# A change to a kernel

A Trainium2 kernel in raw Bass. Each change is traced through the code before it is run; then its result is given, and at the end why.

## The inputs

From the reference program:

~~~python
kernel_name = 'mk_lm_tower_d1_tok_ids256_r4_93c154'
~~~

The reference program's inputs, by name, type and shape:

~~~text
x: int32 [16, 1024]
L0_tok_W1: float32 [64, 128]
L0_tok_b1: float32 [128]
L0_tok_ln_g: float32 [128]
L0_tok_ln_b: float32 [128]
L0_tok_W2: float32 [128, 64]
L0_tok_b2: float32 [64]
L0_ffn_route_id: int32 [64]
L0_ffn_Wi: float32 [128, 64]
L0_ffn_bi: float32 [128]
L0_ffn_Wr: float32 [2, 16, 128, 128]
L0_ffn_br: float32 [2, 16, 128]
L0_ffn_Ws: float32 [2, 1, 128, 128]
L0_ffn_bs: float32 [2, 1, 128]
L0_ffn_Wo: float32 [64, 128]
L0_ffn_bo: float32 [64]
~~~

## The kernel

This version passes the check below. Parts that the changes do not touch are left out, as marked.

~~~python
import math
from contextlib import ExitStack
import concourse.bass as bass
from concourse import mybir
ALU = mybir.AluOpType
ACT = mybir.ActivationFunctionType
AX = mybir.AxisListType
F32 = mybir.dt.float32
F16 = mybir.dt.float16
BF16 = mybir.dt.bfloat16
I32 = mybir.dt.int32
F32R = mybir.dt.float32r
B, T, D, H = 16, 1024, 64, 128
P = 128
NT = T // P
HALF = T // 2
NG = 4
GROUP = T // NG
E = 16
EROW = 2 * H + 2
CHUNK = 4
TABLE_STEPS = 2 + 3 + 4 * (E // CHUNK)
PARTS = 2
ROWS = 2 * PARTS * PARTS
EPS = 1e-5
TINY = 1e-30
PREP_FOLD = 5
GW_STEPS = 1 + 4 + 2 + 2
PREP_VAR = 18
PREP_PARTS = 25
ENTRY = 4 * H + 2
WI_SCALE = 64.0
Y_SCALE = 1024.0
def tower(nc, x, w1, b1, ln_g, ln_b_col, w2, b2x2, route, wi_t, bi, experts, shared, wo_t, box2, row_mask, out):
    ctx = ExitStack()
    with ctx:
        def sb(name, shape, dt=F32):
            return ctx.enter_context(nc.sbuf_tensor(name, shape, dt))
        def sem(name):
            return ctx.enter_context(nc.semaphore(name))
        def next_place():
            return -(-nc.sbuf_base // 32) * 32
        select_at = next_place()
        stage = sb("stage", [P, E * EROW])
        wsel = nc.alloc_sbuf_tensor_at("wsel", [P, 2, NG, ENTRY], F32R, offset=select_at)
        shared_at = next_place()
        sb("shared_place", [P, B * T], BF16)
        def at(name, shape, dt, offset):
            return nc.alloc_sbuf_tensor_at(name, shape, dt, offset=shared_at + offset)
        mlp_x = at("mlp_x", [P, B // 2, HALF], F16, 0)
        h1 = at("h1", [P, T], F32, 0)
        h1_hi = at("h1_hi", [P, T], F32R, 4 * T)
        h1_lo = at("h1_lo", [P, T], F32R, 8 * T)
        h2 = at("h2", [P, T], F32, 12 * T)
        h2_hi = at("h2_hi", [P, T], F32R, 16 * T)
        h2_lo = at("h2_lo", [P, T], F32R, 20 * T)
        h3 = at("h3", [P, T], F32, 24 * T)
        h1_end = at("h1_end", [P, T], F32, 4 * T)
        h2_end = at("h2_end", [P, T], F32, 8 * T)
        h3_end = at("h3_end", [P, T], F32, 28 * T)
        ident = sb("ident", [P, P])
        ident16 = sb("ident16", [P, P], F16)
        ones = sb("ones", [D, P])
# ... lines 64 to 74 left out
        mask_sb = sb("mask_sb", [1, 2 * PARTS, ROWS])
        mask16 = sb("mask16", [1, 2 * PARTS, P], F16)
        shared_sb = sb("shared_sb", [P, 1, EROW])
        table = sb("table", [P, E + 1, ENTRY], F32R)
        route_i = sb("route_i", [1, B * NG], I32)
        route_f = sb("route_f", [1, 3, B * NG])
        route_e = sb("route_e", [1, B * NG], I32)
# ... lines 82 to 84 left out
        prep = [probs_at + 4 * 4 * T]
        def early(name, shape, dt=F32):
            place = nc.alloc_sbuf_tensor_at(name, shape, dt, offset=prep[0])
            prep[0] += 4 * math.prod(shape[1:])
            assert prep[0] <= probs_at + 4 * NT * T
            return place
# ... lines 91 to 102 left out
        h_t = sb("h_t", [P, 2, HALF])
        h_all_at = next_place()
        h_all = sb("h_all", [P, B * NT * D])
        wide = [nc.alloc_sbuf_tensor_at(f"wide{n}", [P, NG, ENTRY], F32, offset=h_all_at + n * 5 * 4 * NT * D)
                for n in range(2)]
        h_sum = sb("h_sum", [P, B * NT])
        xn = sb("xn", [P, 2, NT * D])
# ... lines 110 to 131 left out
        ps_s = ctx.enter_context(nc.psum_tensor("ps_s", [P, 2, T], F32))
        ps_o = ctx.enter_context(nc.psum_tensor("ps_o", [P, HALF], F32))
        ps_a = ctx.enter_context(nc.psum_tensor("ps_a", [P, HALF], F32))
        ps_b = ctx.enter_context(nc.psum_tensor("ps_b", [P, HALF], F32))
        ps_c = ctx.enter_context(nc.psum_tensor("ps_c", [P, HALF], F32))
        hid = (ps_o, ps_a)
        tps = (ps_b, ps_c)
        staging = stage[:, :].rearrange("p (e r) -> p e r", r=EROW)
        scratch = nc.dram_tensor("mlp_rows", [ROWS, B * T], F16, kind="Internal").ap()
        s_load = {k: sem(f"s_load_{k}") for k in ("w1", "rows", "x", "w2", "ln_b", "route", "ffn", "table")}
# ... lines 142 to 162 left out
        LN = ("sum", "cen", "sq", "ssq", "var", "rstd", "norm", "hi", "lo")
# ... lines 164 to 188 left out
        s_h3 = sem("s_h3")
# ... lines 190 to 197 left out
        s_sel = [sem(f"s_sel{i}") for i in range(2)]
        s_store = [sem(f"s_store{i}") for i in range(2)]
        s_wide = [sem(f"s_wide{n}") for n in range(2)]
        s_wide_sum = sem("s_wide_sum")
        END = ("std", "root", "yn_t_dve", "yn_t_act", "h1_act", "h1_dve", "l1", "h2_act", "h2_dve", "l2",
               "h3_act", "h3_dve", "h3_late", "wo", "y", "ytt", "out", "store")
        end = {k: sem(f"s_end_{k}") for k in END}
        block = ctx.enter_context(nc.Block())
        def wait(eng, s, n):
            if not isinstance(n, int) or n > 0:
                eng.wait_ge(s, n)
        def pipeline(eng, turn, first, last, turns):
            def whole(i):
                turn(i, i % 2, lambda d: 0 <= i + d < B)
            for i in range(first):
                whole(i)
            with eng.Fori(0, (last + 1 - first) // 2) as pair:
                turn(pair * 2 + first, first % 2, lambda d: True)
                turn(pair * 2 + (first + 1), (first + 1) % 2, lambda d: True)
            for i in range(last + 1, turns):
                whole(i)
        STEPS = B // 2
        MAIN_LOOP = (4, B - 3, B)
        QUADS = 4
        B1, B2, B3 = B - 1, B - 2, B - 3
        Q1, Q2, Q3 = B1 % 2, B2 % 2, B3 % 2
        def rows(quad):
            return slice(quad * P // QUADS, (quad + 1) * P // QUADS)
        def store_rows(eng, copy):
            eng.dma_start(scratch.rearrange("(c n) (p f) -> c p n f", c=PARTS, f=P)[copy],
                          mr_part[:, :, :, :].rearrange("p n k f -> p (n k) f")).then_inc(s_scratch, 16)
        def load_rows(eng, quads):
            eng.wait_ge(s_scratch, 32)
            eng.wait_ge(s_zero, 1)
            for quad in quads:
                tokens = scratch.rearrange("r (u k t) -> k r u t", k=QUADS, t=HALF)
                eng.dma_start(mlp_x[quad * P // QUADS:(quad + 1) * P // QUADS:P // QUADS // ROWS, :, :], tokens[quad]).then_inc(s_rows, 16)
        def by_place(part):
            return y_turned[:, part, :].rearrange("p (j f d) -> p f j d", f=2, d=D)
        def tiles(ap):
            return ap.rearrange("p (k d) -> p k d", d=D)
        def halves(ap):
            return ap.rearrange("p (j f d) -> p f j d", f=2, d=D)
        def by_half(ap):
            return ap.rearrange("p (f j d) -> p f j d", f=2, d=D)
        def group_bank(banks, g):
            if len(banks) == NG:
                return banks[g][:, 0:GROUP]
            return banks[g // 2][:, (g % 2) * GROUP:(g % 2 + 1) * GROUP]
        BANKS = [ps_s[:, s, f * HALF:(f + 1) * HALF] for s in range(2) for f in range(2)]
        ORDER = (0, 2, 1, 3)
        END1 = {0: BANKS[3], 2: ps_o, 1: BANKS[0], 3: ps_c}
        END2 = {0: ps_a, 2: ps_b, 1: BANKS[2], 3: BANKS[3]}
        END_WO = (ps_o, ps_c)
        END_Y = (ps_a, ps_b)
        def group(g):
            return slice(g * GROUP, (g + 1) * GROUP)
        def side(ap, n):
            return by_half(ap)[:, :, 2 * n:2 * n + 2, :]
        def by_parity(ap):
            return ap[:, :].rearrange("p (j f t) -> p f j t", f=2, t=P)
        def over_d(ap):
            return ap.unsqueeze(2).to_broadcast([P, NT, D])
        def batch(ap, i, n=NT * D):
            return ap[:, bass.ts(i, n)]
        @block.sync
        def _(sp):
# ... lines 265 to 272 left out
            def turned(b, q):
                wait(sp, n1["lo"], b + 1)
                wait(sp, s_score, 8 * (b - 1))
                sp.sem_inc(s_turned, 1)
                sp.dma_start_transpose(hi_lo[:, q, :].rearrange("p (k t) -> p k t", t=P),
                                       hl[:, :, :].rearrange("p k d -> p (k d)")).then_inc(s_hilo[q], 16)
            def swap(b, q):
                sp.wait_ge(s_hilo[q], (b - q) * 8 + 16)
                sp.dma_start(lo_hi[0:D, q, :], hi_lo[D:P, q, :]).then_inc(s_lohi[q], 16)
                sp.dma_start(lo_hi[D:P, q, :], hi_lo[0:D, q, :]).then_inc(s_lohi[q], 16)
            def turned_y(b):
                wait(sp, s_in, 2 * b)
                wait(sp, n2["lo"], b + 1)
                sp.sem_inc(s_turned, 1)
                sp.dma_start_transpose(yn_t[:, :, :].rearrange("p s (j t) -> p (s j) t", t=P),
                                       hl2[:, :, :].rearrange("p s k -> p (s k)")).then_inc(s_ynt, 16)
            def turned_out(b):
                wait(sp, s_out, b)
                wait(sp, s_y_lo, b + 1)
                sp.sem_inc(s_turned, 1)
                sp.dma_start_transpose(y_turned[:, :, :].rearrange("p s (j t) -> p (s j) t", t=P),
                                       y_part[:, :, :].rearrange("p s k -> p (s k)")).then_inc(s_yturned, 16)
            def select(b, q):
                wait(sp, s_h3, 4 * (b - 1))
                for g in range(NG):
                    e = sp.value_load(route_e[0:1, bass.ds(b * NG + g, 1)], min_val=0, max_val=E)
                    sp.dma_start(wsel[:, q, g, :].bitcast(F32), table[:, bass.ds(e, 1), :].bitcast(F32))\
                      .then_inc(s_sel[q], 16)
            def store(b, q):
                wait(sp, s_out, b + 1)
                sp.dma_start(out[bass.ds(b, 1), :, :].rearrange("o (k p) d -> p (o k) d", p=P),
                             tiles(y_out[:, q, :])).then_inc(s_store[q], 16)
            def select_wide(n, b):
                sp.wait_ge(s_out, 5 * n + 5)
                for g in range(NG):
                    e = sp.value_load(route_e[0:1, bass.ds(b * NG + g, 1)], min_val=0, max_val=E)
                    sp.dma_start(wide[n][:, g, :], table[:, bass.ds(e, 1), :].bitcast(F32)).then_inc(s_wide[n], 16)
            for b in range(2):
                turned(b, b)
                swap(b, b)
            sp.wait_ge(s_route, 6)
            def turn(i, q, has):
                if isinstance(i, int) and i == 2:
                    sp.wait_ge(s_table, TABLE_STEPS)
                if has(-2):
                    select(i - 2, q)
                if has(-4):
                    turned_out(i - 4)
                later = has(1) and not (isinstance(i, int) and i == 0)
                if later:
                    turned(i + 1, 1 - q)
                if later:
                    swap(i + 1, 1 - q)
                if isinstance(i, int) and i == B1:
                    select_wide(0, B1)
                if has(-4):
                    store(i - 4, q)
                if isinstance(i, int) and i == B2:
                    select_wide(1, B2)
                if has(-1):
                    turned_y(i - 1)
# ... lines 334 to 346 left out
        def _(pool):
# ... lines 348 to 357 left out
            def step(ins):
                steps[0] += 1
                ins.then_inc(s_gw, 1)
                pool.wait_ge(s_gw, steps[0])
            pool.wait_ge(s_load["rows"], 32)
            pool.dma_start(staging, experts).then_inc(s_load["table"], 16)
            pool.dma_start(shared_sb[:, 0, :], shared).then_inc(s_load["table"], 16)
            pool.memset(mask16[:, :, :], 0.0).then_inc(s_gw, 1)
            steps[0] += 1
# ... lines 367 to 376 left out
            def rstd(n, s, b):
                wait(pool, s["ssq"], b + 1)
                wait(pool, s["norm"], b)
                pool.tensor_tensor(lnstat[:, n, 1, :], lnstat[:, n, 0, :], eps_sb[:, :], ALU.add)\
                    .then_inc(s["var"], 1)
                wait(pool, s["var"], b + 1)
                pool.tensor_tensor(lnstat[:, n, 2, :], lnstat[:, n, 1, :], minus_half[:, :], ALU.pow)\
                    .then_inc(s["rstd"], 1)
            def low(s, x_n, x_hi, x_lo, b):
                wait(pool, s["hi"], b + 1)
                pool.tensor_tensor(x_lo, tiles(x_n), x_hi, ALU.subtract).then_inc(s["lo"], 1)
            def low_x(b, q):
                low(n1, xn[:, q, :], hl[:, :, 0:D], hl[:, :, D:2 * D], b)
            def low_y(b):
                low(n2, yn[:, :], tiles(hl2[:, 0, :]), tiles(hl2[:, 1, :]), b)
            def middle(b, x_m):
                wait(pool, s_mid, b)
                pool.tensor_tensor(mean[:, :], h_sum[:, bass.ts(b, NT)], d_inv[:, :], ALU.mult).then_inc(s_mean, 1)
                wait(pool, s_mean, b + 1)
                pool.tensor_tensor(tiles(x_m), tiles(batch(h_all, b)), over_d(mean[:, :]), ALU.add)\
                    .then_inc(s_mid, 1)
# ... lines 398 to 401 left out
            def add_low(b):
                wait(pool, s_mid, b + 1)
                pool.wait_ge(s_yturned, b * 16 + 16)
                pool.tensor_tensor(by_half(batch(h_all, b)), by_half(batch(h_all, b)), by_place(1), ALU.add)\
                    .then_inc(s_y_added, 1)
            def widen(n):
                pool.wait_ge(s_wide[n], 16 * NG)
                pool.tensor_tensor(wide[n][:, :, 0:2 * H], wide[n][:, :, 0:2 * H], wide[n][:, :, 2 * H:4 * H], ALU.add)\
                    .then_inc(s_wide_sum, 1)
            def turn(i, q, has):
                last = isinstance(i, int) and i == B1
                if last:
                    widen(1)
                if has(1) and not (isinstance(i, int) and i == 0):
                    low_x(i + 1, 1 - q)
                if has(-4):
                    add_low(i - 4)
                if has(-1):
                    rstd(1, n2, i - 1)
                    low_y(i - 1)
                if last:
                    widen(0)
                if has(2):
                    rstd(0, n1, i + 2)
                if has(-1):
                    wait(pool, n2["norm"], i)
                    middle(i - 1, batch(h_all, i - 1))
# ... lines 429 to 432 left out
        def _(pe):
            def keep_awake(n, bank):
                for _ in range(n):
                    pe.matmul(bank, ident16[:, :], ident16[:, :].unsqueeze(1).to_broadcast([P, HALF // P, P]),
                              start=True, stop=True)
            pe.wait_ge(s_load["w1"], 32)
            pe.wait_ge(s_ones, 1)
            pe.matmul(ps_a[:, 0:H], ones[:, :], w1_sb[:, :], start=True, stop=True).then_inc(s_usum, 1)
# ... lines 441 to 500 left out
            def context(i, q, chunks):
                for c in chunks:
                    if c == 0:
                        wait(pe, s_ctx, i)
                    wait(pe, s_exp, 8 * i + c + 1)
                    for f in range(2):
                        m = pe.matmul(ps_o[f * D:(f + 1) * D, :], xn[:, q, c * D:(c + 1) * D],
                                      probs[:, c, f * HALF:(f + 1) * HALF], start=(c == 0), stop=(c == NT - 1))
                    m.then_inc(s_pv, 1)
            def ctx_transposes(b):
                wait(pe, s_ctx, b + 1)
                wait(pe, s_out if isinstance(b, int) and b == B1 else s_y, b - 2)
                for j in range(NT // 2):
                    m = pe.transpose(ps_c[:, j * P:(j + 1) * P], ctx_t[:, j * P:(j + 1) * P], ident[:, :])
                m.then_inc(s_ctxt, 1)
            def yn_transposes(b, bank):
                wait(pe, n2["norm"], b + 1)
                for j in range(NT // 2):
                    m = pe.transpose(bank[:, j * P:(j + 1) * P], yn[:, j * P:(j + 1) * P], ident[:, :])
                m.then_inc(s_ytn, 1)
            def inner(b):
# ... lines 522 to 526 left out
                for n, (t, s) in enumerate(((0, 0), (1, 0), (0, 1))):
                    if n == 2 and isinstance(b, int) and b == B1:
                        pe.wait_ge(n2["lo"], B)
                    for f, bank in enumerate((ps_a, ps_b)):
                        m = pe.matmul(bank[:, :], wi_part[f * D:(f + 1) * D, t, :], yn_t[f * D:(f + 1) * D, s, :],
# ... lines 532 to 534 left out
            def layer(b, q, n, hi_there, lo_there, x_hi, x_lo, done, banks):
                per = len(banks) // 2
                for g in range(NG):
                    wait(pe, hi_there, NG * b + g + 1)
                    o = group_bank(banks, g)
                    hi, lo = (x[:, g * GROUP:(g + 1) * GROUP] for x in (x_hi, x_lo))
                    w_hi, w_lo = (wsel[:, q, g, (2 * t + n) * H:(2 * t + n + 1) * H] for t in range(2))
                    if per == 2:
                        keep_awake(1, ps_c[:, :])
                    if per == 2 and n == 1:
                        wait(pe, s_h2, 4 * b + g + 1)
                    pe.matmul(o, w_hi, hi, start=True, stop=False)
                    pe.matmul(o, w_lo, hi, start=False, stop=False)
                    wait(pe, lo_there, NG * b + g + 1)
                    m = pe.matmul(o, w_hi, lo, start=False, stop=True)
                    if per == 2 or g % 2 == 1:
                        m.then_inc(done, 1)
            def layer1(b, q, banks):
                pe.wait_ge(s_sel[q], (b - q) * 32 + 64)
                layer(b, q, 0, s_h1_hi, s_h1_lo, h1_hi, h1_lo, s_l1, banks)
            def layer2(b, q, banks):
                layer(b, q, 1, s_h2_hi, s_h2_lo, h2_hi, h2_lo, s_l2, banks)
            def outer(b, bank, late=2):
                for f in range(2):
                    wait(pe, s_h3, 4 * b + late * f + 2)
                    m = pe.matmul(bank[f * D:(f + 1) * D, :], wo_sb[:, :], h3[:, f * HALF:(f + 1) * HALF],
                                  start=True, stop=True)
                m.then_inc(s_wo, 1)
            def y_transposes(b, bank):
                wait(pe, s_y, b + 1)
                for j in range(NT // 2):
                    m = pe.transpose(bank[:, j * P:(j + 1) * P], y_t[:, j * P:(j + 1) * P], ident[:, :])
                m.then_inc(s_ytt, 1)
            EARLY, LATE = range(NT // 2), range(NT // 2, NT)
# ... lines 569 to 593 left out
            def turn(i, q, has):
                if isinstance(i, int) and i < 3:
                    filling_turn(i, q)
                    return
                if has(0):
                    scores(i, q, 0)
                if has(-1):
                    context(i - 1, 1 - q, LATE)
                if has(-2):
                    inner(i - 2)
                if has(0):
                    scores(i, q, 1)
                if has(-1):
                    ctx_transposes(i - 1)
                if has(-3):
                    wait(pe, s_h1, 2 * (i - 1))
                    layer2(i - 3, 1 - q, (ps_a, ps_b))
                if has(0):
                    scores(i, q, 2)
                    context(i, q, EARLY)
                if has(-3):
                    wait(pe, s_ctxn, i)
                    outer(i - 3, ps_c)
                if has(0):
                    scores(i, q, 3)
                if isinstance(i, int) and i == B1:
                    y_transposes(B - 4, ps_c)
                if has(-2):
                    wait(pe, s_h3, 4 * (i - 2))
                    layer1(i - 2, q, (ps_a, ps_b))
            pipeline(pe, turn, *MAIN_LOOP)
            bank = BANKS
            def wide_layer(n, layer, g, src, o):
                return pe.matmul(o, wide[n][:, g, layer * H:(layer + 1) * H], src[:, group(g)], start=True, stop=True)
            def second_last(layer, pair, src, o, done):
                for g in (2 * pair, 2 * pair + 1):
                    m = wide_layer(1, layer, g, src, o[:, (g % 2) * GROUP:(g % 2 + 1) * GROUP])
                m.then_inc(done, 1)
            context(B1, Q1, LATE)
            inner(B2)
            ctx_transposes(B1)
            layer2(B3, Q3, bank[0:2])
            pe.wait_ge(s_h1, 2 * B1)
            pe.wait_ge(s_wide_sum, 1)
            second_last(0, 0, h1, ps_a, s_l1)
            second_last(0, 1, h1, ps_b, s_l1)
            outer(B3, bank[2])
            pe.wait_ge(s_h2, NG * B2 + 2)
            second_last(1, 0, h2, bank[3], s_l2)
            pe.wait_ge(n2["norm"], B)
            for j in range(NT // 2):
                m = pe.transpose((ps_o, bank[0])[j // 2][:, (j % 2) * P:(j % 2 + 1) * P], yn[:, j * P:(j + 1) * P], ident[:, :])
                if j % 2 == 1:
                    m.then_inc(s_ytn, 1)
            pe.wait_ge(s_h2, NG * B2 + 4)
            second_last(1, 1, h2, ps_c, s_l2)
            y_transposes(B3, bank[2])
# ... lines 651 to 654 left out
                  .then_inc(s_in, 1)
            pe.wait_ge(end["h3_late"], 2)
            outer(B2, bank[1], late=0)
            pe.wait_ge(s_wide_sum, 2)
            for n, g in enumerate(ORDER):
                pe.wait_ge(end["h1_act"], n // 2 + 1)
                pe.wait_ge(end["h1_dve"], n // 2 + 1)
                wide_layer(0, 0, g, h1_end, END1[g][:, 0:GROUP]).then_inc(end["l1"], 1)
            pe.wait_ge(s_out, B3 + 1)
            for n, g in enumerate(ORDER):
                pe.wait_ge(end["h2_dve" if n % 2 else "h2_act"], n // 2 + 1)
                wide_layer(0, 1, g, h2_end, END2[g][:, 0:GROUP]).then_inc(end["l2"], 1)
            def outer_end(n):
                pe.wait_ge(end["h3_act"], n + 1)
                pe.wait_ge(end["h3_dve"], n + 1)
                for f in range(2):
                    m = pe.matmul(END_WO[n][f * D:(f + 1) * D, 0:GROUP], wo_sb[:, :], h3_end[:, group(2 * f + n)],
                                  start=True, stop=True)
                m.then_inc(end["wo"], 1)
# ... lines 674 to 682 left out
        def _(act):
# ... lines 684 to 723 left out
            def square(s, dst, b):
                wait(act, s["cen"], b + 1)
                wait(act, s["ssq"], b)
                act.activation(dst[:, :], batch(h_all, b), ACT.Square, scale=float(D) ** -0.5).then_inc(s["sq"], 1)
            def exps(i, q, g):
                for c in (2 * g, 2 * g + 1):
                    if c == 0:
                        wait(act, s_rden, i - 1)
                    wait(act, s_score, 8 * i + c + 1)
                    wait(act, s_pv, 8 * (i - 1) + c + 1)
                    act.activation(probs[:, c, :], ps_s[:, c % 2, :], ACT.Exp, scale=float(D) ** -0.5,
                                   accum_out=denom[:, q, c:c + 1]).then_inc(s_exp, 1)
            def inner_relus(b, parities=(0, 1)):
                for f in parities:
                    bank = (ps_a, ps_b)[f]
                    wait(act, s_in, 2 * b + f + 1)
                    wait(act, s_h1_lo, NG * b)
                    act.activation(by_parity(h1)[:, f], bank[:, :].rearrange("p (j t) -> p j t", t=P), ACT.Relu,
                                   bias=bi_sb[:, :], scale=1.0 / WI_SCALE).then_inc(s_h1, 1)
            def relus(b, q, n, dst, src_done, read, per, done, banks):
                for g in range(NG):
                    if len(banks) == NG:
                        wait(act, src_done, 2 * b + g + 1)
                    elif g % 2 == 0:
                        wait(act, src_done, 2 * b + g // 2 + 1)
                    if g == 0:
                        wait(act, read, per * b)
                        act.wait_ge(s_sel[q], (b - q) * 32 + 64)
                    act.activation(dst[:, g * GROUP:(g + 1) * GROUP],
                                   group_bank(banks, g), ACT.Relu,
                                   bias=wsel[:, q, g, 4 * H + n:4 * H + n + 1].bitcast(F32)).then_inc(done, 1)
            def relus1(b, q, banks):
                relus(b, q, 0, h2, s_l1, s_h2_lo, NG, s_h2, banks)
            def relus2(b, q, banks):
                relus(b, q, 1, h3, s_l2, s_wo, 1, s_h3, banks)
            def add_bo(b, bank):
                wait(act, s_wo, b + 1)
                if isinstance(b, int) and b >= B3:
                    wait(act, s_ytt, b - B3 + 1)
                else:
                    wait(act, s_y_lo, b)
                act.activation(y_t[:, :], bank, ACT.Identity, bias=bo_sb[:, :]).then_inc(s_y, 1)
            for u in range(STEPS + 1):
                mlp_step(u)
# ... lines 768 to 771 left out
            def turn(i, q, has):
                begun = isinstance(i, int) and i == 0
                if has(0) and not begun:
                    exps(i, q, 0)
                if has(2) and not begun:
                    square(n1, xsq, i + 2)
                if has(-2):
                    inner_relus(i - 2)
                if has(0):
                    exps(i, q, 1)
                if has(-1):
                    square(n2, ysq, i - 1)
                if has(-3):
                    relus2(i - 3, 1 - q, (ps_a, ps_b))
                if has(0):
                    exps(i, q, 2)
                if has(-3):
                    add_bo(i - 3, ps_c[:, :])
                if has(0):
                    exps(i, q, 3)
                if has(-2):
                    relus1(i - 2, q, (ps_a, ps_b))
            pipeline(act, turn, *MAIN_LOOP)
            bank = BANKS
            act.activation(warm[:, 1:2], eps_sb[:, 0:1], ACT.Sqrt).then_inc(s_warm, 1)
            def relu(dst, src, bias, done):
                act.activation(dst, src, ACT.Relu, bias=bias).then_inc(done, 1)
            def wide_bias(n, layer, g):
                return wide[n][:, g, 4 * H + layer:4 * H + layer + 1]
            inner_relus(B2)
            wait(act, s_wo, B3)
            for g in range(NG):
                if g == 2:
                    square(n2, ysq, B1)
                act.wait_ge(s_l2, 2 * B3 + g // 2 + 1)
                relu(h3[:, group(g)], group_bank(bank[0:2], g), wsel[:, Q3, g, 4 * H + 1:4 * H + 2].bitcast(F32), s_h3)
            act.wait_ge(n2["ssq"], B)
            act.wait_ge(n2["norm"], B1)
            act.activation(lnstat[:, 1, 1, :], lnstat[:, 1, 0, :], ACT.Sqrt, bias=eps_sb[:, 0:1]).then_inc(end["std"], 1)
            act.wait_ge(s_wide_sum, 1)
            act.wait_ge(s_h2_lo, NG * B2)
            for g in range(NG):
                act.wait_ge(s_l1, 2 * B2 + g // 2 + 1)
# ... lines 815 to 820 left out
            for g in range(2):
                relu(h3[:, group(g)], group_bank((bank[3], ps_c), g), wide_bias(1, 1, g), s_h3)
            act.wait_ge(s_in, 2 * B1 + 1)
            for n in range(2):
                act.activation(by_parity(h1_end)[:, 0, n::2], ps_a[:, :].rearrange("p (j t) -> p j t", t=P)[:, n::2], ACT.Relu,
                               bias=bi_sb[:, :]).then_inc(end["h1_act"], 1)
            add_bo(B2, bank[1])
            act.wait_ge(s_wide_sum, 2)
            for n in range(2):
                act.wait_ge(end["l1"], 2 * n + 1)
                relu(h2_end[:, group(n)], END1[n][:, 0:GROUP], wide_bias(0, 0, n), end["h2_act"])
# ... lines 832 to 839 left out
        def _(dve):
            done = [0]
            def step(ins, chained=True):
                done[0] += 1
                ins.then_inc(s_prep, 1)
                if chained:
                    dve.wait_ge(s_prep, done[0])
# ... lines 847 to 883 left out
            assert done[0] == PREP_PARTS, done[0]
            dve.wait_ge(s_load["table"], 32)
            dve.wait_ge(s_ident, 4)
            made = [0]
            def entry(ins, chained=True):
                made[0] += 1
                ins.then_inc(s_table, 1)
                if chained:
                    dve.wait_ge(s_table, made[0])
            hi, lo, bias = (table[:, :, a:z] for a, z in ((0, 2 * H), (2 * H, 4 * H), (4 * H, ENTRY)))
            for n in range(2):
                m = shared_sb[:, 0, n * H:(n + 1) * H]
                entry(dve.tensor_tensor(m, m, ident[:, :], ALU.add))
            w = shared_sb[:, :, 0:2 * H]
            entry(dve.tensor_copy(hi[:, E:E + 1], w))
            entry(dve.tensor_tensor(lo[:, E:E + 1], w, hi[:, E:E + 1].bitcast(F32), ALU.subtract), chained=False)
            entry(dve.tensor_copy(bias[:, E:E + 1].bitcast(F32), shared_sb[:, :, 2 * H:]), chained=False)
            def experts_to_table(n):
                m, e = staging[:, n:n + CHUNK, :], slice(n, n + CHUNK)
                added = shared_sb[:, :, :].to_broadcast([P, CHUNK, EROW])
                entry(dve.tensor_tensor(m, m, added, ALU.add))
                entry(dve.tensor_copy(hi[:, e], m[:, :, 0:2 * H]))
                entry(dve.tensor_tensor(lo[:, e], m[:, :, 0:2 * H], hi[:, e].bitcast(F32), ALU.subtract), chained=False)
                entry(dve.tensor_copy(bias[:, e].bitcast(F32), m[:, :, 2 * H:]), chained=False)
            experts_to_table(0)
            experts_to_table(CHUNK)
            dve.wait_ge(s_load["route"], 16)
            dve.tensor_scalar(route_f[:, 0, :], route_i[:, :], -float(E), None, ALU.add).then_inc(s_route, 1)
            dve.tensor_scalar(route_f[:, 1, :], route_i[:, :], 0.0, None, ALU.is_ge).then_inc(s_route, 1)
            dve.wait_ge(s_route, 2)
            dve.scalar_tensor_tensor(route_f[:, 2, :], route_i[:, :], float(E - 1), route_f[:, 1, :],
                                     ALU.is_le, ALU.mult).then_inc(s_route, 1)
            dve.wait_ge(s_route, 3)
            dve.tensor_tensor(route_f[:, 1, :], route_f[:, 0, :], route_f[:, 2, :], ALU.mult).then_inc(s_route, 1)
            dve.wait_ge(s_route, 4)
            dve.tensor_scalar(route_e[:, :], route_f[:, 1, :], float(E), None, ALU.add).then_inc(s_route, 2)
            dve.wait_ge(s_load["ffn"], 16 * 5)
            dve.tensor_scalar(wi_part[:, 0, :], wi_sb[:, :], WI_SCALE, None, ALU.mult).then_inc(s_wi, 1)
            dve.wait_ge(s_wi, 1)
            dve.scalar_tensor_tensor(wi_part[:, 1, :], wi_sb[:, :], WI_SCALE, wi_part[:, 0, :],
# ... lines 924 to 950 left out
            def centre(b):
                x = tiles(batch(h_all, b))
                total = h_sum[:, bass.ts(b, NT)]
                dve.tensor_reduce(total, x, AX.X, ALU.add).then_inc(n1["sum"], 1)
                wait(dve, n1["sum"], b + 1)
                dve.scalar_tensor_tensor(x, over_d(total), -1.0 / D, x, ALU.mult, ALU.add).then_inc(n1["cen"], 1)
            def squares(n, s, b, x_sq):
                wait(dve, s["sq"], b + 1)
                wait(dve, s["var"], b)
                dve.tensor_reduce(lnstat[:, n, 0, :], tiles(x_sq[:, :]), AX.X, ALU.add).then_inc(s["ssq"], 1)
            def norm(n, s, b, x_n):
                wait(dve, s["rstd"], b + 1)
                dve.tensor_tensor(tiles(x_n), tiles(batch(h_all, b)), over_d(lnstat[:, n, 2, :]), ALU.mult)\
                   .then_inc(s["norm"], 1)
                wait(dve, s["norm"], b + 1)
            def norm_x(b, q):
                norm(0, n1, b, xn[:, q, :])
                if not isinstance(b, int) or b >= 1:
                    dve.wait_ge(s_hilo[1 - q], (b - 1 - (1 - q)) * 8 + 16)
                dve.tensor_copy(hl[:, :, 0:D], tiles(xn[:, q, :])).then_inc(n1["hi"], 1)
            def norm_y(b):
                wait(dve, n2["lo"], b)
                norm(1, n2, b, yn[:, :])
                if not isinstance(b, int) or b >= 1:
                    dve.wait_ge(s_ynt, b * 16)
                dve.tensor_copy(hl2[:, 0, :], yn[:, :]).then_inc(n2["hi"], 1)
            dve.wait_ge(s_load["w2"], 32)
            for u in range(STEPS + 2):
                mlp_step(u)
            dve.wait_ge(s_h, B)
            def high(b, g, n, src, hi, there, per, read, done):
                wait(dve, read, 2 * b)
                wait(dve, there, per * b + (g + n) * per // NG)
                h = slice(g * GROUP, (g + n) * GROUP)
                dve.tensor_copy(hi[:, h], src[:, h]).then_inc(done, n)
            def rest(b, g, n, src, hi, lo, hi_done, done):
                h = slice(g * GROUP, (g + n) * GROUP)
                wait(dve, hi_done, NG * b + g + n)
                dve.tensor_tensor(lo[:, h], src[:, h], hi[:, h].bitcast(F32), ALU.subtract).then_inc(done, n)
            def high1(b, g, n):
                wait(dve, s_h1, 2 * b + 2)
                high(b, g, n, h1, h1_hi, s_h1, 2, s_l1, s_h1_hi)
            def low1(b, g, n):
                rest(b, g, n, h1, h1_hi, h1_lo, s_h1_hi, s_h1_lo)
            def high2(b, g, n):
                high(b, g, n, h2, h2_hi, s_h2, 4, s_l2, s_h2_hi)
            def low2(b, g, n):
                rest(b, g, n, h2, h2_hi, h2_lo, s_h2_hi, s_h2_lo)
            def split_y(b):
                wait(dve, s_y, b + 1)
                wait(dve, s_yturned, b * 16)
                dve.tensor_scalar(y_part[:, 0, :], y_t[:, :], 1.0 / Y_SCALE, None, ALU.mult).then_inc(s_y_hi, 1)
                wait(dve, s_y_hi, b + 1)
                dve.scalar_tensor_tensor(y_part[:, 1, :], y_part[:, 0, :], -Y_SCALE, y_t[:, :], ALU.mult, ALU.add)\
                   .then_inc(s_y_lo, 1)
            def result_turned(b, q):
                wait(dve, s_y_added, b + 1)
                if not isinstance(b, int) or b >= 2:
                    dve.wait_ge(s_store[q], (b - q) * 8)
                for f in range(2):
                    m = dve.scalar_tensor_tensor(by_half(y_out[:, q, :])[:, f], by_place(0)[:, f], Y_SCALE,
                                                 by_half(batch(h_all, b))[:, f], ALU.mult, ALU.add)
                m.then_inc(s_out, 1)
            def result(b, q, bank, x_m):
                wait(dve, s_ytt, b - B + 5)
                wait(dve, s_mid, b + 1)
                dve.wait_ge(s_store[q], (b - q) * 8)
                dve.tensor_tensor(by_half(y_out[:, q, :]), halves(bank), by_half(x_m), ALU.add)\
                   .then_inc(s_out, 1)
            def ctx_out(b):
                wait(dve, s_pv, 8 * (b + 1))
                wait(dve, s_ctxt, b)
                dve.tensor_copy(ctx_t[:, :], ps_o[:, :]).then_inc(s_ctx, 1)
            def attended(b, q):
                wait(dve, s_exp, 8 * (b + 1))
                dve.reciprocal(rdenom[:, :], denom[:, q, :]).then_inc(s_rden, 1)
                wait(dve, s_rden, b + 1)
                wait(dve, s_ctxt, b + 1)
                rd = rdenom[:, :].rearrange("p (f j) -> p f j", f=2).unsqueeze(3).to_broadcast([P, 2, NT // 2, D])
                dve.tensor_tensor(by_half(ctx_n[:, :]), halves(ps_c[:, :]), rd, ALU.mult).then_inc(s_ctxn, 1)
                wait(dve, s_ctxn, b + 1)
                dve.tensor_tensor(batch(h_all, b), batch(h_all, b), ctx_n[:, :], ALU.add).then_inc(n2["cen"], 1)
            def turn(i, q, has):
                if has(-3):
                    for f in range(2):
                        high2(i - 3, 2 * f, 2)
                        low2(i - 3, 2 * f, 2)
                begun = isinstance(i, int) and i == 0
                if begun:
                    experts_to_table(2 * CHUNK)
                    experts_to_table(3 * CHUNK)
                    assert made[0] == TABLE_STEPS, made[0]
                if has(2) and not begun:
                    centre(i + 2)
                if has(-1):
                    ctx_out(i - 1)
                if has(1) and not (isinstance(i, int) and i == 0):
                    norm_x(i + 1, 1 - q)
                if has(-1):
                    attended(i - 1, 1 - q)
                if has(-2):
                    high1(i - 2, 0, 2)
                    low1(i - 2, 0, 2)
                if has(-1):
                    squares(1, n2, i - 1, ysq)
                if has(-2):
                    high1(i - 2, 2, 2)
                    low1(i - 2, 2, 2)
                if has(-4):
                    result_turned(i - 4, q)
                if has(2) and not begun:
                    squares(0, n1, i + 2, xsq)
                if has(-1):
                    norm_y(i - 1)
                if has(-3) and not (isinstance(i, int) and i == B1):
                    split_y(i - 3)
# ... lines 1067 to 1076 left out
            def step_root(ins):
                root[0] += 1
                ins.then_inc(end["root"], 1)
                dve.wait_ge(end["root"], root[0])
# ... lines 1081 to 1084 left out
            step_root(dve.scalar_tensor_tensor(rest3, lnstat[:, 1, 0, :], EPS, half_sq, ALU.add, ALU.mult))
            dve.scalar_tensor_tensor(lnstat[:, 1, 2, :], rest3, 1.5, first, ALU.add, ALU.mult).then_inc(n2["rstd"], 1)
            wait(dve, n2["lo"], B1)
            wait(dve, n2["rstd"], B)
            dve.tensor_tensor(tiles(yn[:, :]), tiles(batch(h_all, B1)), over_d(lnstat[:, 1, 2, :]), ALU.mult)\
               .then_inc(n2["norm"], 1)
            dve.wait_ge(s_ytn, 1)
            dve.tensor_copy(ctx_t[:, 0:2 * P], ps_o[:, 0:2 * P]).then_inc(end["yn_t_dve"], 1)
            def relu(dst, src, bias, done):
                dve.tensor_scalar(dst, src, bias, 0.0, ALU.add, ALU.max).then_inc(done, 1)
            def wide_bias(n, layer, g):
                return wide[n][:, g, 4 * H + layer:4 * H + layer + 1]
            dve.wait_ge(s_wide_sum, 2)
            dve.wait_ge(s_wo, B3 + 1)
            dve.wait_ge(s_l2, 2 * B2 + 2)
            for g in (2, 3):
# ... lines 1101 to 1119 left out
def kernel(x, L0_tok_W1, L0_tok_b1, L0_tok_ln_g, L0_tok_ln_b, L0_tok_W2, L0_tok_b2, L0_ffn_route_id,
# ... lines 1121 to 1124 left out
    def col(v):
        return np.asarray(v).reshape(-1, 1)
# ... lines 1127 to 1152 left out
    for name, a in arrays.items():
        a = np.ascontiguousarray(a)
        given[f"in_{name}"] = a
        args.append(nc.dram_tensor(f"in_{name}", a.shape, mybir.dt.from_np(a.dtype), kind="ExternalInput").ap())
    args.append(nc.dram_tensor("out_h", (B, T, D), F32, kind="ExternalOutput").ap())
# ... lines 1158 to 1161 left out
~~~

## The check

Each version is built for the chip and then run in the instruction-level simulator with its race detector on. The run must end, and the outputs must be finite and agree with the reference within bounds. A version can fail by a data race, a semaphore race, a deadlock, NaN or inf, wrong values, a read of memory that it has not written, or a refusal by the build. The simulator fills memory that was never written with NaN and refuses most reads of bytes that still belong to an earlier tile.

## Change 1, to the kernel above

~~~diff
--- before.py
+++ after.py
@@ -19,7 +19,7 @@
 E = 16
 EROW = 2 * H + 2
 CHUNK = 4
-TABLE_STEPS = 2 + 3 + 4 * (E // CHUNK)
+TABLE_STEPS = 2 + 1 + 4 + 5 * (E // CHUNK)
 PARTS = 2
 ROWS = 2 * PARTS * PARTS
 EPS = 1e-5
@@ -28,7 +28,12 @@
 GW_STEPS = 1 + 4 + 2 + 2
 PREP_VAR = 18
 PREP_PARTS = 25
-ENTRY = 4 * H + 2
+TERMS = 3
+BIAS = TERMS * H
+ENTRY = BIAS + 2
+H_SCALE = 1024.0
+W_SCALE = 64.0
+C_SCALE = W_SCALE / H_SCALE
 WI_SCALE = 64.0
 Y_SCALE = 1024.0
 def tower(nc, x, w1, b1, ln_g, ln_b_col, w2, b2x2, route, wi_t, bi, experts, shared, wo_t, box2, row_mask, out):
@@ -40,24 +45,29 @@
             return ctx.enter_context(nc.semaphore(name))
         def next_place():
             return -(-nc.sbuf_base // 32) * 32
-        select_at = next_place()
-        stage = sb("stage", [P, E * EROW])
-        wsel = nc.alloc_sbuf_tensor_at("wsel", [P, 2, NG, ENTRY], F32R, offset=select_at)
+        stage = sb("stage", [P, (E + 1) * EROW])
         shared_at = next_place()
         sb("shared_place", [P, B * T], BF16)
         def at(name, shape, dt, offset):
             return nc.alloc_sbuf_tensor_at(name, shape, dt, offset=shared_at + offset)
         mlp_x = at("mlp_x", [P, B // 2, HALF], F16, 0)
         h1 = at("h1", [P, T], F32, 0)
-        h1_hi = at("h1_hi", [P, T], F32R, 4 * T)
-        h1_lo = at("h1_lo", [P, T], F32R, 8 * T)
-        h2 = at("h2", [P, T], F32, 12 * T)
-        h2_hi = at("h2_hi", [P, T], F32R, 16 * T)
-        h2_lo = at("h2_lo", [P, T], F32R, 20 * T)
-        h3 = at("h3", [P, T], F32, 24 * T)
+        h1_hi = at("h1_hi", [P, T], F16, 4 * T)
+        h1_lo = at("h1_lo", [P, T], F16, 6 * T)
+        h2 = at("h2", [P, T], F32, 8 * T)
+        h2_hi = at("h2_hi", [P, T], F16, 12 * T)
+        h2_lo = at("h2_lo", [P, T], F16, 14 * T)
+        h3 = at("h3", [P, T], F32, 16 * T)
         h1_end = at("h1_end", [P, T], F32, 4 * T)
-        h2_end = at("h2_end", [P, T], F32, 8 * T)
-        h3_end = at("h3_end", [P, T], F32, 28 * T)
+        h2_end = at("h2_end", [P, T], F32, 20 * T)
+        h3_end = at("h3_end", [P, T], F32, 24 * T)
+        def entries(name, shape):
+            offset = next_place()
+            sb(f"{name}_place", [P, math.prod(shape) * ENTRY])
+            return [nc.alloc_sbuf_tensor_at(f"{name}{dt.name}", [P, *shape, n * ENTRY], dt, offset=offset)
+                    for dt, n in ((F16, 2), (F32, 1))]
+        table, table32 = entries("table", (E + 1,))
+        wsel, wsel32 = entries("wsel", (2, NG))
         ident = sb("ident", [P, P])
         ident16 = sb("ident16", [P, P], F16)
         ones = sb("ones", [D, P])
@@ -75,7 +85,6 @@
         mask_sb = sb("mask_sb", [1, 2 * PARTS, ROWS])
         mask16 = sb("mask16", [1, 2 * PARTS, P], F16)
         shared_sb = sb("shared_sb", [P, 1, EROW])
-        table = sb("table", [P, E + 1, ENTRY], F32R)
         route_i = sb("route_i", [1, B * NG], I32)
         route_f = sb("route_f", [1, 3, B * NG])
         route_e = sb("route_e", [1, B * NG], I32)
@@ -103,7 +112,7 @@
         h_t = sb("h_t", [P, 2, HALF])
         h_all_at = next_place()
         h_all = sb("h_all", [P, B * NT * D])
-        wide = [nc.alloc_sbuf_tensor_at(f"wide{n}", [P, NG, ENTRY], F32, offset=h_all_at + n * 5 * 4 * NT * D)
+        wide = [nc.alloc_sbuf_tensor_at(f"wide{n}", [P, NG, EROW], F32, offset=h_all_at + n * 5 * 4 * NT * D)
                 for n in range(2)]
         h_sum = sb("h_sum", [P, B * NT])
         xn = sb("xn", [P, 2, NT * D])
@@ -198,7 +207,6 @@
         s_sel = [sem(f"s_sel{i}") for i in range(2)]
         s_store = [sem(f"s_store{i}") for i in range(2)]
         s_wide = [sem(f"s_wide{n}") for n in range(2)]
-        s_wide_sum = sem("s_wide_sum")
         END = ("std", "root", "yn_t_dve", "yn_t_act", "h1_act", "h1_dve", "l1", "h2_act", "h2_dve", "l2",
                "h3_act", "h3_dve", "h3_late", "wo", "y", "ytt", "out", "store")
         end = {k: sem(f"s_end_{k}") for k in END}
@@ -296,8 +304,7 @@
                 wait(sp, s_h3, 4 * (b - 1))
                 for g in range(NG):
                     e = sp.value_load(route_e[0:1, bass.ds(b * NG + g, 1)], min_val=0, max_val=E)
-                    sp.dma_start(wsel[:, q, g, :].bitcast(F32), table[:, bass.ds(e, 1), :].bitcast(F32))\
-                      .then_inc(s_sel[q], 16)
+                    sp.dma_start(wsel32[:, q, g, :], table32[:, bass.ds(e, 1), :]).then_inc(s_sel[q], 16)
             def store(b, q):
                 wait(sp, s_out, b + 1)
                 sp.dma_start(out[bass.ds(b, 1), :, :].rearrange("o (k p) d -> p (o k) d", p=P),
@@ -306,7 +313,7 @@
                 sp.wait_ge(s_out, 5 * n + 5)
                 for g in range(NG):
                     e = sp.value_load(route_e[0:1, bass.ds(b * NG + g, 1)], min_val=0, max_val=E)
-                    sp.dma_start(wide[n][:, g, :], table[:, bass.ds(e, 1), :].bitcast(F32)).then_inc(s_wide[n], 16)
+                    sp.dma_start(wide[n][:, g, :], staging[:, bass.ds(e, 1), :]).then_inc(s_wide[n], 16)
             for b in range(2):
                 turned(b, b)
                 swap(b, b)
@@ -360,7 +367,7 @@
                 ins.then_inc(s_gw, 1)
                 pool.wait_ge(s_gw, steps[0])
             pool.wait_ge(s_load["rows"], 32)
-            pool.dma_start(staging, experts).then_inc(s_load["table"], 16)
+            pool.dma_start(staging[:, 0:E], experts).then_inc(s_load["table"], 16)
             pool.dma_start(shared_sb[:, 0, :], shared).then_inc(s_load["table"], 16)
             pool.memset(mask16[:, :, :], 0.0).then_inc(s_gw, 1)
             steps[0] += 1
@@ -404,14 +411,7 @@
                 pool.wait_ge(s_yturned, b * 16 + 16)
                 pool.tensor_tensor(by_half(batch(h_all, b)), by_half(batch(h_all, b)), by_place(1), ALU.add)\
                     .then_inc(s_y_added, 1)
-            def widen(n):
-                pool.wait_ge(s_wide[n], 16 * NG)
-                pool.tensor_tensor(wide[n][:, :, 0:2 * H], wide[n][:, :, 0:2 * H], wide[n][:, :, 2 * H:4 * H], ALU.add)\
-                    .then_inc(s_wide_sum, 1)
             def turn(i, q, has):
-                last = isinstance(i, int) and i == B1
-                if last:
-                    widen(1)
                 if has(1) and not (isinstance(i, int) and i == 0):
                     low_x(i + 1, 1 - q)
                 if has(-4):
@@ -419,8 +419,6 @@
                 if has(-1):
                     rstd(1, n2, i - 1)
                     low_y(i - 1)
-                if last:
-                    widen(0)
                 if has(2):
                     rstd(0, n1, i + 2)
                 if has(-1):
@@ -538,15 +536,15 @@
                     wait(pe, hi_there, NG * b + g + 1)
                     o = group_bank(banks, g)
                     hi, lo = (x[:, g * GROUP:(g + 1) * GROUP] for x in (x_hi, x_lo))
-                    w_hi, w_lo = (wsel[:, q, g, (2 * t + n) * H:(2 * t + n + 1) * H] for t in range(2))
+                    w_hi, w_rest, w_low = (wsel[:, q, g, (2 * t + n) * H:(2 * t + n + 1) * H] for t in range(TERMS))
                     if per == 2:
                         keep_awake(1, ps_c[:, :])
                     if per == 2 and n == 1:
                         wait(pe, s_h2, 4 * b + g + 1)
                     pe.matmul(o, w_hi, hi, start=True, stop=False)
-                    pe.matmul(o, w_lo, hi, start=False, stop=False)
+                    pe.matmul(o, w_rest, hi, start=False, stop=False)
                     wait(pe, lo_there, NG * b + g + 1)
-                    m = pe.matmul(o, w_hi, lo, start=False, stop=True)
+                    m = pe.matmul(o, w_low, lo, start=False, stop=True)
                     if per == 2 or g % 2 == 1:
                         m.then_inc(done, 1)
             def layer1(b, q, banks):
@@ -634,7 +632,7 @@
             ctx_transposes(B1)
             layer2(B3, Q3, bank[0:2])
             pe.wait_ge(s_h1, 2 * B1)
-            pe.wait_ge(s_wide_sum, 1)
+            pe.wait_ge(s_wide[1], 16 * NG)
             second_last(0, 0, h1, ps_a, s_l1)
             second_last(0, 1, h1, ps_b, s_l1)
             outer(B3, bank[2])
@@ -655,7 +653,7 @@
                   .then_inc(s_in, 1)
             pe.wait_ge(end["h3_late"], 2)
             outer(B2, bank[1], late=0)
-            pe.wait_ge(s_wide_sum, 2)
+            pe.wait_ge(s_wide[0], 16 * NG)
             for n, g in enumerate(ORDER):
                 pe.wait_ge(end["h1_act"], n // 2 + 1)
                 pe.wait_ge(end["h1_dve"], n // 2 + 1)
@@ -751,7 +749,7 @@
                         act.wait_ge(s_sel[q], (b - q) * 32 + 64)
                     act.activation(dst[:, g * GROUP:(g + 1) * GROUP],
                                    group_bank(banks, g), ACT.Relu,
-                                   bias=wsel[:, q, g, 4 * H + n:4 * H + n + 1].bitcast(F32)).then_inc(done, 1)
+                                   bias=wsel32[:, q, g, BIAS + n:BIAS + n + 1], scale=1.0 / C_SCALE).then_inc(done, 1)
             def relus1(b, q, banks):
                 relus(b, q, 0, h2, s_l1, s_h2_lo, NG, s_h2, banks)
             def relus2(b, q, banks):
@@ -794,21 +792,21 @@
             pipeline(act, turn, *MAIN_LOOP)
             bank = BANKS
             act.activation(warm[:, 1:2], eps_sb[:, 0:1], ACT.Sqrt).then_inc(s_warm, 1)
-            def relu(dst, src, bias, done):
-                act.activation(dst, src, ACT.Relu, bias=bias).then_inc(done, 1)
+            def relu(dst, src, bias, done, scale=1.0):
+                act.activation(dst, src, ACT.Relu, bias=bias, scale=scale).then_inc(done, 1)
             def wide_bias(n, layer, g):
-                return wide[n][:, g, 4 * H + layer:4 * H + layer + 1]
+                return wide[n][:, g, 2 * H + layer:2 * H + layer + 1]
             inner_relus(B2)
             wait(act, s_wo, B3)
             for g in range(NG):
                 if g == 2:
                     square(n2, ysq, B1)
                 act.wait_ge(s_l2, 2 * B3 + g // 2 + 1)
-                relu(h3[:, group(g)], group_bank(bank[0:2], g), wsel[:, Q3, g, 4 * H + 1:4 * H + 2].bitcast(F32), s_h3)
+                relu(h3[:, group(g)], group_bank(bank[0:2], g), wsel32[:, Q3, g, BIAS + 1:BIAS + 2], s_h3, 1.0 / C_SCALE)
             act.wait_ge(n2["ssq"], B)
             act.wait_ge(n2["norm"], B1)
             act.activation(lnstat[:, 1, 1, :], lnstat[:, 1, 0, :], ACT.Sqrt, bias=eps_sb[:, 0:1]).then_inc(end["std"], 1)
-            act.wait_ge(s_wide_sum, 1)
+            act.wait_ge(s_wide[1], 16 * NG)
             act.wait_ge(s_h2_lo, NG * B2)
             for g in range(NG):
                 act.wait_ge(s_l1, 2 * B2 + g // 2 + 1)
@@ -825,7 +823,7 @@
                 act.activation(by_parity(h1_end)[:, 0, n::2], ps_a[:, :].rearrange("p (j t) -> p j t", t=P)[:, n::2], ACT.Relu,
                                bias=bi_sb[:, :]).then_inc(end["h1_act"], 1)
             add_bo(B2, bank[1])
-            act.wait_ge(s_wide_sum, 2)
+            act.wait_ge(s_wide[0], 16 * NG)
             for n in range(2):
                 act.wait_ge(end["l1"], 2 * n + 1)
                 relu(h2_end[:, group(n)], END1[n][:, 0:GROUP], wide_bias(0, 0, n), end["h2_act"])
@@ -890,21 +888,24 @@
                 ins.then_inc(s_table, 1)
                 if chained:
                     dve.wait_ge(s_table, made[0])
-            hi, lo, bias = (table[:, :, a:z] for a, z in ((0, 2 * H), (2 * H, 4 * H), (4 * H, ENTRY)))
+            scaled, rest_of, low_scale = (table[:, :, 2 * t * H:2 * (t + 1) * H] for t in range(TERMS))
             for n in range(2):
                 m = shared_sb[:, 0, n * H:(n + 1) * H]
                 entry(dve.tensor_tensor(m, m, ident[:, :], ALU.add))
-            w = shared_sb[:, :, 0:2 * H]
-            entry(dve.tensor_copy(hi[:, E:E + 1], w))
-            entry(dve.tensor_tensor(lo[:, E:E + 1], w, hi[:, E:E + 1].bitcast(F32), ALU.subtract), chained=False)
-            entry(dve.tensor_copy(bias[:, E:E + 1].bitcast(F32), shared_sb[:, :, 2 * H:]), chained=False)
+            entry(dve.tensor_copy(staging[:, E:E + 1, :], shared_sb[:, :, :]))
+            def to_entries(e):
+                w = staging[:, e, 0:2 * H]
+                entry(dve.tensor_scalar(scaled[:, e], w, W_SCALE, None, ALU.mult))
+                entry(dve.scalar_tensor_tensor(rest_of[:, e], w, W_SCALE, scaled[:, e], ALU.mult, ALU.subtract),
+                      chained=False)
+                entry(dve.tensor_scalar(low_scale[:, e], w, C_SCALE, None, ALU.mult), chained=False)
+                entry(dve.tensor_copy(table32[:, e, BIAS:ENTRY], staging[:, e, 2 * H:EROW]), chained=False)
             def experts_to_table(n):
                 m, e = staging[:, n:n + CHUNK, :], slice(n, n + CHUNK)
                 added = shared_sb[:, :, :].to_broadcast([P, CHUNK, EROW])
                 entry(dve.tensor_tensor(m, m, added, ALU.add))
-                entry(dve.tensor_copy(hi[:, e], m[:, :, 0:2 * H]))
-                entry(dve.tensor_tensor(lo[:, e], m[:, :, 0:2 * H], hi[:, e].bitcast(F32), ALU.subtract), chained=False)
-                entry(dve.tensor_copy(bias[:, e].bitcast(F32), m[:, :, 2 * H:]), chained=False)
+                to_entries(e)
+            to_entries(slice(E, E + 1))
             experts_to_table(0)
             experts_to_table(CHUNK)
             dve.wait_ge(s_load["route"], 16)
@@ -982,11 +983,11 @@
                 wait(dve, read, 2 * b)
                 wait(dve, there, per * b + (g + n) * per // NG)
                 h = slice(g * GROUP, (g + n) * GROUP)
-                dve.tensor_copy(hi[:, h], src[:, h]).then_inc(done, n)
+                dve.tensor_scalar(hi[:, h], src[:, h], 1.0 / H_SCALE, None, ALU.mult).then_inc(done, n)
             def rest(b, g, n, src, hi, lo, hi_done, done):
                 h = slice(g * GROUP, (g + n) * GROUP)
                 wait(dve, hi_done, NG * b + g + n)
-                dve.tensor_tensor(lo[:, h], src[:, h], hi[:, h].bitcast(F32), ALU.subtract).then_inc(done, n)
+                dve.scalar_tensor_tensor(lo[:, h], hi[:, h], -H_SCALE, src[:, h], ALU.mult, ALU.add).then_inc(done, n)
             def high1(b, g, n):
                 wait(dve, s_h1, 2 * b + 2)
                 high(b, g, n, h1, h1_hi, s_h1, 2, s_l1, s_h1_hi)
@@ -1093,8 +1094,9 @@
             def relu(dst, src, bias, done):
                 dve.tensor_scalar(dst, src, bias, 0.0, ALU.add, ALU.max).then_inc(done, 1)
             def wide_bias(n, layer, g):
-                return wide[n][:, g, 4 * H + layer:4 * H + layer + 1]
-            dve.wait_ge(s_wide_sum, 2)
+                return wide[n][:, g, 2 * H + layer:2 * H + layer + 1]
+            for n in range(2):
+                dve.wait_ge(s_wide[n], 16 * NG)
             dve.wait_ge(s_wo, B3 + 1)
             dve.wait_ge(s_l2, 2 * B2 + 2)
             for g in (2, 3):
~~~

### Trace

1. The hunks in order.
   - `TABLE_STEPS` gets a new formula. `TERMS`, `BIAS`, `H_SCALE`, `W_SCALE` and `C_SCALE` appear, and `ENTRY` falls from 514 to 386 words.
   - `stage` grows to 17 rows. `wsel` leaves the bytes of `stage`. `h1_hi`, `h1_lo`, `h2_hi` and `h2_lo` become F16, and the offsets in `shared_place` move. `entries` makes F16 and F32 views of `table` and `wsel`.
   - `wide` shrinks to `EROW` words per group, and `s_wide_sum` goes.
   - SP: `select` copies `table32` to `wsel32`; `select_wide` copies `staging`.
   - Pool: experts land in `staging[:, 0:E]`; `widen` and its two calls go.
   - PE: `layer` uses three weight terms; the tail waits on `s_wide`.
   - ACT: scale `1/C_SCALE`, bias at `BIAS`, waits on `s_wide`.
   - DVE: the table is built by `to_entries`; `high` and `rest` are scaled; the tail waits on both `s_wide`.

2. Does the step count match? Two additions on `shared_sb` and one copy to `staging[:, E:E + 1, :]` make 3. `to_entries(slice(E, E + 1))` adds 4, giving 7. Each `experts_to_table` makes 1 + 4, and four calls give 20. The total is 27. `TABLE_STEPS` = 2 + 1 + 4 + 20 = 27. The assertion holds and SP's wait at turn 2 is reachable.

3. Are the entry hazards on DVE covered? The Trainium skill's VectorE page says the drain does not make a same-engine read-after-write safe. The copy to row E is chained, so `scaled` reads it after the wait. `scaled` is chained, so `rest_of` reads finished bytes. The three unchained writes go to disjoint columns, and their inputs are not overwritten: the next chunk adds into other `staging` rows. The chunk addition is chained before its own reads. All three of these read-after-write dependencies have a wait.

4. Is every byte of an entry written before `select` reads it? F16 columns 0..767 come from three terms of 256, which is 1536 bytes. F32 words 384 and 385 are the bias, bytes 1536..1543. An F16 row has 772 elements, 1544 bytes, equal to 386 words. Rows 0..15 come from four chunks and row 16 from the shared entry. SP passes `sp.wait_ge(s_table, TABLE_STEPS)` before the first `select`, so no unwritten byte is copied.

5. Is `staging` whole for `select_wide`? Index e runs 0..16, and there are now 17 rows. Rows 0..15 hold expert plus shared after the chained addition, and row 16 the shared copy with the identity added. `select_wide` runs at turns 14 and 15, after SP's wait for 27 at turn 2. Nothing overwrites `stage` now, because `wsel` has its own place. Both sides are F32 with 258 words, so this HWDGE copy has no cast.

6. Does `wide` overlap live data? Each copy is 4 × 258 × 4 = 4128 bytes at offset 0 or 10240 of `h_all`. A batch is 2048 bytes, so batches 0..2 and 5..7 are touched. The guard `s_out >= 5n + 5` covers batches 0..4 and 5..9. The footprint lies inside the former one.

7. Which waits went with `widen`? Pool waited for `s_wide[n] >= 64` and then raised `s_wide_sum`: first for n = 1, then n = 0. PE now waits `s_wide[1] >= 64` before `second_last`, which uses `wide[1]`, and `s_wide[0] >= 64` before `wide_layer(0, ...)`. ACT does the same before `wide_bias(1, ...)` and `wide_bias(0, ...)`. DVE waits for both. Four DMAs of 16 make 64, and nothing else increments these semaphores, so 64 means all four landed. Pool itself touches at that turn batches 11 and 14, outside 0..2 and 5..7. No printed access loses its order.

8. Does the new map of `shared_place` collide? T = 1024. `h1` 0..4T, `h1_hi` 4T..6T, `h1_lo` 6T..8T, `h2` 8T..12T, `h2_hi` 12T..14T, `h2_lo` 14T..16T, `h3` 16T..20T, `h2_end` 20T..24T, `h3_end` 24T..28T; the place is 32T bytes. The F16 tensors take 2T bytes each, so they fit. `mlp_x` is 8 × 512 × 2 = 8T, the range that `h1` and `h1_hi` covered before; `h1_lo` is written after `h1_hi` of the same group, through `wait(dve, hi_done, ...)`, so it comes no earlier than the old access to that range.

9. `h1_end` at 4T now covers `h1_lo` too. Is a PE read of `h1_lo` still open when ACT writes `h1_end`? The last printed reader is `layer1(B3)` in turn 15. ACT waits `s_in >= 2*B1 + 1`, raised by a PE matmul late in the tail. The TensorE page states that matmuls start and complete in program order, so the earlier reads are finished. DVE's writes of `h1_lo` precede them through `wait(pe, lo_there, ...)`. The DVE half of `h1_end` is in lines left out.

10. Do the numbers agree? `hi` = h/1024 and `lo` = h − 1024·`hi`. Weights are 64w, the rest 64w − fp16(64w), and w/16. The sum is (64w)(hi) + (w/16)(lo) = w·h/16. ACT uses scale 16 and adds the bias after it, since it computes func(scale·in + bias). Truncation is around 2^-22 relative; small h leaves a residue that `lo` carries to about 3e-8. Overflow needs h above 6.7e7 or w above 1023. The wide path is unscaled F32: `relu` defaults to scale 1.0, and only the `h3` of B3 gets `1.0 / C_SCALE`. Batches up to B3 pass through `relus`, with the scale. The two paths are consistent.

11. Are operands legal? Weights and moving data are both F16 in `layer`; column (4 + 1 + 1)·128 = 768 is inside 772. `scalar_tensor_tensor` has two SBUF inputs starting at partition 0, and its outputs are in SBUF, so the PSUM write rule does not apply. The bias is F32 [P, 1].

12. WAR on the split buffers and slots: `high` waits `s_l1` or `s_l2` >= 2b, met only when all three matmuls of batch b − 1 are done, which frees both `hi` and `lo`. First trip b = 0 skips it; b = 7 needs 14. `select(b)` waits `s_h3 >= 4(b − 1)`, so batch b − 2's slot is read out by PE and ACT.

13. Space: `stage` +1032, `table` 34952 to 26248, `wsel` +12352 now apart. The net is about +4680 bytes per partition, some alignment aside. The total cannot be formed from the printed lines, so this risk stays open.

14. Weighing: no fault was found. The riskiest access is `h1_end` over `h1_lo`, closed for ACT by `act.wait_ge(s_in, 2 * B1 + 1)` behind in-order PE reads. The remaining risks are space and the unseen lines. The forecast is that the version passes.

Verdict before the run: it passes the check (chance of passing: 84 in 100).

### Result

The version read memory that it had not written, or went out of bounds.

~~~text
RuntimeError: Attempt to read data for sbuf tensor tablefloat32_61 (id: 21) accessed memory that's potentially conflicting with
  - tablefloat16_60 (line 67, 
~~~

## Trying a fix

The message refuses a read of `tablefloat32_61`, id 21, because its bytes may conflict with `tablefloat16_60`, whose place it gives as line 67; the text is cut after that number. `entries` lays both tensors at one offset. `to_entries` writes `scaled`, `rest_of` and `low_scale` through the F16 tensor, bytes 0 to 1535 of each row, and only the two bias words through `table32`. `select` then reads all 386 words as `table32`. The added `entries` lines set this off: equal bytes do not make two tensors one. `wsel32` repeats the slip: the DMA writes it, PE reads `wsel`. A repair must read each byte through the tensor that wrote it. Copying the whole row as F16 would move the refusal to the bias, so weights and biases need separate tensors.

~~~diff
--- before.py
+++ after.py
@@ -30,6 +30,5 @@
 PREP_PARTS = 25
 TERMS = 3
-BIAS = TERMS * H
-ENTRY = BIAS + 2
+ENTRY = 2 * TERMS * H
 H_SCALE = 1024.0
 W_SCALE = 64.0
@@ -62,11 +61,8 @@
         h2_end = at("h2_end", [P, T], F32, 20 * T)
         h3_end = at("h3_end", [P, T], F32, 24 * T)
-        def entries(name, shape):
-            offset = next_place()
-            sb(f"{name}_place", [P, math.prod(shape) * ENTRY])
-            return [nc.alloc_sbuf_tensor_at(f"{name}{dt.name}", [P, *shape, n * ENTRY], dt, offset=offset)
-                    for dt, n in ((F16, 2), (F32, 1))]
-        table, table32 = entries("table", (E + 1,))
-        wsel, wsel32 = entries("wsel", (2, NG))
+        table = sb("table", [P, E + 1, ENTRY], F16)
+        table_bias = sb("table_bias", [P, E + 1, 2])
+        wsel = sb("wsel", [P, 2, NG, ENTRY], F16)
+        wsel_bias = sb("wsel_bias", [P, 2, NG, 2])
         ident = sb("ident", [P, P])
         ident16 = sb("ident16", [P, P], F16)
@@ -206,4 +202,5 @@
         s_out = sem("s_out")
         s_sel = [sem(f"s_sel{i}") for i in range(2)]
+        s_sel_bias = [sem(f"s_sel_bias{i}") for i in range(2)]
         s_store = [sem(f"s_store{i}") for i in range(2)]
         s_wide = [sem(f"s_wide{n}") for n in range(2)]
@@ -305,5 +302,6 @@
                 for g in range(NG):
                     e = sp.value_load(route_e[0:1, bass.ds(b * NG + g, 1)], min_val=0, max_val=E)
-                    sp.dma_start(wsel32[:, q, g, :], table32[:, bass.ds(e, 1), :]).then_inc(s_sel[q], 16)
+                    sp.dma_start(wsel[:, q, g, :], table[:, bass.ds(e, 1), :]).then_inc(s_sel[q], 16)
+                    sp.dma_start(wsel_bias[:, q, g, :], table_bias[:, bass.ds(e, 1), :]).then_inc(s_sel_bias[q], 16)
             def store(b, q):
                 wait(sp, s_out, b + 1)
@@ -747,8 +745,8 @@
                     if g == 0:
                         wait(act, read, per * b)
-                        act.wait_ge(s_sel[q], (b - q) * 32 + 64)
+                        act.wait_ge(s_sel_bias[q], (b - q) * 32 + 64)
                     act.activation(dst[:, g * GROUP:(g + 1) * GROUP],
                                    group_bank(banks, g), ACT.Relu,
-                                   bias=wsel32[:, q, g, BIAS + n:BIAS + n + 1], scale=1.0 / C_SCALE).then_inc(done, 1)
+                                   bias=wsel_bias[:, q, g, n:n + 1], scale=1.0 / C_SCALE).then_inc(done, 1)
             def relus1(b, q, banks):
                 relus(b, q, 0, h2, s_l1, s_h2_lo, NG, s_h2, banks)
@@ -803,5 +801,5 @@
                     square(n2, ysq, B1)
                 act.wait_ge(s_l2, 2 * B3 + g // 2 + 1)
-                relu(h3[:, group(g)], group_bank(bank[0:2], g), wsel32[:, Q3, g, BIAS + 1:BIAS + 2], s_h3, 1.0 / C_SCALE)
+                relu(h3[:, group(g)], group_bank(bank[0:2], g), wsel_bias[:, Q3, g, 1:2], s_h3, 1.0 / C_SCALE)
             act.wait_ge(n2["ssq"], B)
             act.wait_ge(n2["norm"], B1)
@@ -900,5 +898,5 @@
                       chained=False)
                 entry(dve.tensor_scalar(low_scale[:, e], w, C_SCALE, None, ALU.mult), chained=False)
-                entry(dve.tensor_copy(table32[:, e, BIAS:ENTRY], staging[:, e, 2 * H:EROW]), chained=False)
+                entry(dve.tensor_copy(table_bias[:, e, :], staging[:, e, 2 * H:EROW]), chained=False)
             def experts_to_table(n):
                 m, e = staging[:, n:n + CHUNK, :], slice(n, n + CHUNK)
~~~

Weights now stay F16 and biases F32 from DVE's write through the copy to the read, each in one tensor, so the refusal should go. `TABLE_STEPS` stays 27. Four bias DMAs of 16 give 64 per batch on `s_sel_bias`, and `select` still waits for `s_h3` before reusing a slot. Two more semaphores and four more DMAs per batch are the new load; space hardly changes. Accuracy and the left-out tail, never reached, remain the larger risk. Chance of passing: 80 in 100.

The patched version passed the check.

The pass bears out the cause, and separate tensors for `table` and `wsel` together suffice; no run tested the `wsel` half alone, and the patched version was not run on a chip. The patch only quiets the check: the same bytes reach the same reads, and the values that the program computes stay the same. It gives up the single copy per entry, adding a bias DMA and two semaphores. "weights and biases need separate tensors" is too strong: one tensor read through a view, as `.bitcast(F32)` did before, keeps one owner.

## Why change 1 failed

The rule follows from the message and the stated check: the check goes by tensor, and most reads under one tensor of bytes that another overlapping tensor wrote last are refused. Before the change `table` and `wsel` were one F32R tensor each, and `.bitcast(F32)` only viewed it. The bytes were written and ordered by `sp.wait_ge(s_table, TABLE_STEPS)`, so a chip, which has only addresses, should not be harmed; not run.

On a chip. Only the checker objects to this; by the code and the pages no harm to the result on a chip follows (not run).

The trace in hindsight. Step 4 went wrong. It asked whether "every byte of an entry" is written and answered by byte ranges, mixing "F16 columns 0..767" with "F32 words 384 and 385" as if one tensor held both. It never asked under which name, though the stated check refuses most reads of bytes still belonging to an earlier tile, and the removed lines used `.bitcast(F32)` on one tensor. Step 11 passed `layer`'s F16 weights on dtype and column count alone, missing the same split between `wsel32` and `wsel`.

Step 8 has one slip, which made no fault here. In the printed `turn`, `low1(i - 2, 0, 2)` now writes bytes 6T..7T before `high1(i - 2, 2, 2)`, which wrote them in the old map. So "no earlier than the old access" holds for the range as a whole and not for those bytes; the patched version keeps this map and passed.

Step 14 left the remaining risk to space and the unseen lines, while the fault stood in printed lines.

To carry over. When a change gives one piece of memory two separately allocated tensors, whatever their dtypes, check for each read that the bytes were last written under that same tensor. Separate places for the two dtypes passed here where two tensors at one offset did not.
